# Transformer layer: causal attention, shared FFN and top-2 routed expert FFN

A Trainium2 kernel in raw Bass, and a series of changes to it. Each change is traced through the code, then its result is given.

The kernel takes eight batches of 512 tokens through layer norm, block-causal attention, a second layer norm, a shared FFN and an FFN of eight experts with two per token. In `batch` the five engines overlap the attention of batch `b` with the routing and the shared FFN of batch `b - 1`, and gpsimd scatters each token's row into its two experts' regions of `rows`. Afterwards 28 tiles of 256 rows (`PAIRS`) and 15 blocks of 128 rows (`SINGLES`) are loaded from `rows` by transposing DMAs, multiplied on the tensor engine, and added into `out` by indirect DMAs. Operands are split into a high and a low 16-bit part and multiplied in three passes. Every order between engines comes from counting semaphores such as `gu_mm`, `dn_mm`, `f_h`, `f_lo` and `y_read`, and the eight PSUM banks change hands under those counts.

## The inputs

The reference program's inputs, by name, type and shape:

~~~text
L0_attn_x: float32 [8, 512, 256]
L0_attn_Wq: float32 [256, 256]
L0_attn_Wk: float32 [256, 256]
L0_attn_Wv: float32 [256, 256]
L0_ffn_shared_gate: float32 [512, 256]
L0_ffn_shared_up: float32 [512, 256]
L0_ffn_shared_down: float32 [256, 512]
L0_ffn_gate_w: float32 [8, 256, 512]
L0_ffn_up_w: float32 [8, 256, 512]
L0_ffn_down_w: float32 [8, 512, 256]
L0_ffn_router_w: float32 [8, 256]
L0_ffn_routing_bias: float32 [8]
~~~

## The kernel

This version passes the check below. Parts that the changes do not touch are left out, as marked.

~~~python
from contextlib import ExitStack
import concourse.bass as bass
from concourse import mybir
F32 = mybir.dt.float32
F16 = mybir.dt.float16
BF16 = mybir.dt.bfloat16
I32 = mybir.dt.int32
ALU = mybir.AluOpType
ACT = mybir.ActivationFunctionType
X = mybir.AxisListType.X
ds = bass.ds
P = 128
B, S, D = 8, 512, 256
T = B * S
E, TOPK, I = 8, 2, 512
NB = S // P
KD = D // P
KI = I // P
NP = NB * (NB + 1) // 2
TT = 256
BLOCKS = (TOPK * T - E) // P + E
PAIRS = (TOPK * T // P - E) // 2
SINGLES = BLOCKS - 2 * PAIRS
TAB = PAIRS + SINGLES
EPS = 1e-5
WS = 16.0
NEG = -1e30
FAR = float(1 << 20)
MAT = KD * I
WJ = 3 * MAT
CH = WJ // 4
CHUNKS = 4
REG = T + P
SPARE = E * REG
ROWS = (E + 1) * REG
RW = 2 * D + 2 * (1 + E)
RC = RW // 2
SHARED = T // TT
FFN0 = SHARED + PAIRS
assert PAIRS % 2 == 0 and SINGLES % 4 == 3 and PAIRS // 2 - 1 <= SINGLES
def wait(eng, sem, value):
    if isinstance(value, int) and value <= 0:
        return
    eng.wait_ge(sem, value)
def gate(eng, sem, value, passed):
    if isinstance(value, int) and value <= 0:
        return
    eng.wait_ge(sem, value)
    eng.sem_inc(passed, 1)
class Chain:
    def __init__(self, eng, sem, per, run):
        self.eng, self.sem, self.per, self.run, self.k = eng, sem, per, run, 0
# ... lines 53 to 57 left out
    def last(self):
        self.eng.wait_ge(self.sem, self.run * self.per + self.k)
def build(nc, x, wq_t, wk_t, wv, w_all, router, bias, out):
    with ExitStack() as ctx:
        ctx.enter_context(nc.allow_low_precision(reason="sums of whole numbers below 2^24, written as int32"))
        def sb(name, width, dt):
            return ctx.enter_context(nc.sbuf_tensor(name, [P, width], dt))
        def sem(name):
            return ctx.enter_context(nc.semaphore(name))
        rows = nc.dram_tensor("rows", [ROWS, RC], I32, kind="Internal").ap()
# ... lines 68 to 135 left out
        bank = [ctx.enter_context(nc.psum_tensor(f"bank{i}", [P, 512], F32)) for i in range(8)]
        YB = (bank[4], bank[5])
        G, U, Y = [bank[0], bank[2]], [bank[1], bank[3]], bank[4]
        PT0, PT1, PT2 = bank[5], bank[6], bank[7]
        T_BANK, V_BANK, S_BANK, PV_BANK = (PT0, PT1), (PT2, U[1]), (G[1], PT0, PT1, PT2), (PT1, PT2)
        PX_BANK = PT0
# ... lines 142 to 179 left out
        rows_in = sem("rows_in")
        cnt_mm = sem("cnt_mm")
        tab, tab2 = sem("tab"), sem("tab2")
        tio_rdy = sem("tio_rdy")
        gu_mm = sem("gu_mm")
        f_tanh, f_sg, f_h, f_hi, f_lo = sem("f_tanh"), sem("f_sg"), sem("f_h"), sem("f_hi"), sem("f_lo")
        dn_mm = sem("dn_mm")
        y_read = sem("y_read")
        xt_in = [sem("xt_in0"), sem("xt_in1")]
        xb_in = [sem(f"xb_in{i}") for i in range(4)]
        ax_in = [sem("ax_in0"), sem("ax_in1")]
        aux_b_in, now_put = sem("aux_b_in"), sem("now_put")
        ht_in = [sem("ht_in0"), sem("ht_in1")]
        y_out = sem("y_out")
        out_done = sem("out_done")
        sp_past, pool_past, dve_past, act_past = (sem(f"{n}_past") for n in ("sp", "pool", "dve", "act"))
        R_STEPS = 13
        LN1_STEPS, LN2_STEPS = 7, 6
        T_STEPS, T2_STEPS = 19, 16
        ZERO_ROWS, ROWS_PER = 16, TOPK * NB * 16
        R_MASK = 7
        AW = 2 * (1 + E)
        def at(q):
            return q * (q + 1) // 2
        P32_AT, PHL_AT = (0, P, 4 * P, 0), (0, 8 * P, 2 * P, 8 * P)
        def blk(t3):
            return t3.rearrange("p (n d) -> p n d", n=NB)
        def w_ap(j, part, off, n):
            return w[:, ds(j * (2 * WJ) + (part * WJ + off), n)]
        PASSES = ((0, 0), (0, 1), (1, 0))
        block = ctx.enter_context(nc.Block())
        @block.sync
        def _(sp):
# ... lines 213 to 223 left out
            def w_load(chunk, slot):
                gate(sp, w_lo, chunk - 1, sp_past)
                sp.dma_start(wst[:, slot * CH:(slot + 1) * CH],
                             w_all[:, ds(chunk * CH, CH)]).then_inc(w_in[slot], 16)
            w_load(0, 0)
            w_load(1, 1)
            def x_load(b, done):
                sp.dma_start(blk(x1[:, b * NB * D:(b + 1) * NB * D]),
                             x[b * S:(b + 1) * S, :].rearrange("(n p) d -> p n d", p=P)).then_inc(done, 16)
# ... lines 233 to 243 left out
            def out_base(b):
                gate(sp, y_read, 2 * b + 2, sp_past)
                sp.dma_start(out[ds(b * S, S), :].rearrange("(n p) d -> p n d", p=P),
                             blk(x1[:, ds(b * (NB * D), NB * D)])).then_inc(out_done, 16)
            def xn2_transpose(b, par, last=False):
                if last:
                    sp.wait_ge(s_mm, NB * B)
# ... lines 251 to 258 left out
                sp.dma_start(xrow[par][:, :].rearrange("p (n c) -> p n c", n=NB)[:, :, 0:2 * D],
                             xnrow[:, :].rearrange("p (n c) -> p n c", n=NB)).then_inc(xrow_in, 16)
            def batch(b, par, first=False, final=False):
                g = b * CHUNKS + CHUNKS
                for q in range(NB):
                    part = slice(2 * P * at(q), 2 * P * at(q + 1))
                    gate(sp, pv_mm, 2 * b, sp_past)
                    gate(sp, p_lo, NB * b + q + 1, sp_past)
                    sp.dma_start_transpose(ptr[:, part].rearrange("p (n r) -> p n r", r=P),
                                           phl[:, PHL_AT[q]:PHL_AT[q] + 2 * P * (q + 1)]).then_inc(pt_in[q], 16)
                if first:
                    xn_transpose(1)
                w_load(g, 0)
                w_load(g + 1, 1)
                if first:
                    for later in (2, 3, 4):
                        x_load(later, x_early)
                elif par and not final:
                    sp.dma_start(blk(x1[:, ds(b * (NB * D // 2) + 9 * (NB * D // 2), NB * D)]),
                                 x[ds(b * (S // 2) + 9 * (S // 2), S), :].rearrange("(n p) d -> p n d", p=P)
                                 ).then_inc(x_late, 16)
                if not first and not final:
                    xn_transpose(b + 1)
                w_load(g + 2, 0)
                w_load(g + 3, 1)
                if first:
                    sp.wait_ge(rows_in, ZERO_ROWS)
                xn2_transpose(b, par, last=final)
                if not first:
                    out_base(b - 1)
# ... lines 289 to 292 left out
            batch(B - 1, (B - 1) % 2, final=True)
            def free_rows(read):
                gate(sp, gu_mm, read, sp_past)
            def free_aux(used):
                gate(sp, y_out, used, sp_past)
            def load_tile(n, slot, read, used):
                row = sp.value_load(start_tab[0:1, ds(n, 1)], min_val=0, max_val=ROWS - TT)
                free_rows(read)
                sp.dma_start_transpose(
                    xt[:, slot * 4 * TT:(slot + 1) * 4 * TT].rearrange("p (c r) -> p c r", r=TT),
                    rows[ds(row, TT), 0:D].bitcast(F16)).then_inc(xt_in[slot], 16)
                free_aux(used)
                sp.dma_start(aux[:, slot * AW:(slot + 1) * AW].rearrange("p (a c) -> p a c", a=2),
                             rows[ds(row, TT), D:RC].rearrange("(a p) c -> p a c", p=P)
                             ).then_inc(ax_in[slot], 16)
            def load_block(b, q):
                row = sp.value_load(start_tab[0:1, ds(b + PAIRS, 1)], min_val=0, max_val=ROWS - P)
                if isinstance(b, int) and b < 4:
                    free_rows(2 * FFN0 - 2 + 2 * (q // 2))
                else:
                    free_rows(b + (2 * FFN0 - 3))
                sp.dma_start_transpose(
                    xt[:, q * 4 * P:(q + 1) * 4 * P].rearrange("p (c r) -> p c r", r=P),
                    rows[ds(row, P), 0:D].bitcast(F16)).then_inc(xb_in[q], 16)
            def h_transpose(b, slot):
                if not isinstance(b, int) or b > 1:
                    gate(sp, dn_mm, b + (2 * FFN0 - 1), sp_past)
                gate(sp, f_lo, b + (2 * FFN0 + 1), sp_past)
                sp.dma_start_transpose(
                    ht[:, slot * 8 * P:(slot + 1) * 8 * P].rearrange("p (c r) -> p c r", r=P),
                    h[:, slot * 4 * TT:(slot + 1) * 4 * TT]).then_inc(ht_in[slot], 16)
            sp.wait_ge(tab, T_STEPS)
            sp.wait_ge(rows_in, ZERO_ROWS + B * ROWS_PER)
            load_tile(0, 0, 2 * SHARED - 4, 0)
            load_tile(1, 1, 2 * SHARED - 4, 0)
            out_base(B - 1)
            with sp.Fori(2, PAIRS, 2) as n:
                for s in range(2):
                    load_tile(n + s, s, n * 2 + (2 * SHARED - 2 + 2 * s), n * 32 - (32 - 32 * s))
            sp.wait_ge(tab2, T2_STEPS)
            for b in range(4):
                load_block(b, b)
            for b in range(3):
                h_transpose(b, b % 2)
                load_block(b + 4, b)
            with sp.Fori(0, SINGLES // 4 - 1) as i:
                for s in range(3, 7):
                    h_transpose(i * 4 + s, s % 2)
                    load_block(i * 4 + (s + 4), s % 4)
            for b in range(SINGLES - 4, SINGLES):
                h_transpose(b, b % 2)
            sp.wait_ge(y_out, 32 * PAIRS + 16 * SINGLES)
        @block.gpsimd
        def _(pool):
            cc = nc.gpsimd
            steps = [0]
            def const(ins):
                ins.then_inc(c_rdy, 1)
                steps[0] += 1
            def const_wait():
                pool.wait_ge(c_rdy, steps[0])
            const(cc.iota(tokidx[:, :], pattern=[[P, B * NB]], base=0, channel_multiplier=1))
            pool.wait_ge(c_dve, 1)
            cc.iota(xrow[0][:, 0:RW].bitcast(I32)[:, D:D + 1], pattern=[[0, 1]], base=T,
                    channel_multiplier=1).then_inc(c_pad, 1)
# ... lines 358 to 376 left out
            def rstd_of(i, lns, steps, run, rdy):
                pool.wait_ge(lns, run * steps + 6)
                cc.tensor_tensor(rstd[i][:, :], ve[i][:, :], halves[:, :], ALU.pow).then_inc(rdy, 1)
            def xn_low(b):
                pool.wait_ge(xn_hi, b + 1)
                cc.tensor_tensor(xnrow[:, :].rearrange("p (n c) -> p n c", n=NB)[:, :, D:2 * D], blk(xn32[:, :]),
                                 xnrow[:, :].rearrange("p (n c) -> p n c", n=NB)[:, :, 0:D],
                                 ALU.subtract).then_inc(xn_lo, 1)
            def w_low(g, slot, j, c):
                gate(pool, w_hi, g + 1, pool_past)
                cc.tensor_tensor(w[:, ds(j * (2 * WJ) + (WJ + c * CH), CH)], wst[:, slot * CH:(slot + 1) * CH],
                                 w[:, ds(j * (2 * WJ) + c * CH, CH)], ALU.subtract).then_inc(w_lo, 1)
            def put_idx(b, par):
                if par == 0:
                    pool.wait_ge(rows_in, ZERO_ROWS)
                cc.tensor_copy(xrow[par][:, :].bitcast(I32).rearrange("p (n c) -> p n c", n=NB)[:, :, D],
                               tokidx[:, ds(b * NB, NB)]).then_inc(idx_put, 1)
            def scatter(b, par, k):
                gate(pool, sidx_rdy, b + 1, pool_past)
                gate(pool, xrow_in, b * 16 + 16, pool_past)
                gate(pool, idx_put, b + 1, pool_past)
                for n in range(NB):
                    cc.indirect_dma_start(
                        rows, bass.IndirectOffsetOnAxis(ap=sidx[:, k * NB + n:k * NB + n + 1], axis=0),
                        xrow[par][:, n * RW:(n + 1) * RW].bitcast(I32), None).then_inc(rows_in, 16)
            rstd_of(0, ln1, LN1_STEPS, 0, rstd1_rdy)
            pool.wait_ge(xn_put, 1)
            rstd_of(0, ln1, LN1_STEPS, 1, rstd1_rdy)
            for c in range(2):
                w_low(c, c, 0, c)
            pool.wait_ge(c_dve, 1)
            pool.wait_ge(c_pad, 1)
            cc.dma_start(rows.rearrange("(e r) c -> r e c", e=E + 1)[0:P],
                         xrow[0][:, 0:RW].bitcast(I32).unsqueeze(1).to_broadcast([P, E + 1, RC])
                         ).then_inc(rows_in, 16)
            def batch(b, par, first=False, final=False):
                g = b * CHUNKS + CHUNKS
                if first:
                    xn_low(1)
                w_low(g - 2, 0, b, 2)
                if not first and not final:
                    rstd_of(0, ln1, LN1_STEPS, b + 1, rstd1_rdy)
                w_low(g - 1, 1, b, 3)
                if not first and not final:
                    xn_low(b + 1)
                if first:
                    rstd_of(1, ln2, LN2_STEPS, b, rstd2_rdy)
                w_low(g, 0, b + 1, 0)
                w_low(g + 1, 1, b + 1, 1)
                if not first:
                    put_idx(b - 1, 1 - par)
                    rstd_of(1, ln2, LN2_STEPS, b, rstd2_rdy)
                    for k in range(TOPK):
                        scatter(b - 1, 1 - par, k)
            batch(0, 0, first=True)
            with pool.Fori(1, B - 2, 2) as b:
                for s in range(2):
                    batch(b + s, (1 + s) % 2)
            batch(B - 1, (B - 1) % 2, final=True)
            w_low(E * CHUNKS + 2, 0, E, 2)
            w_low(E * CHUNKS + 3, 1, E, 3)
            for q in range(NB):
                pool.wait_ge(pt_in[q], 16 * B)
            cc.iota(tio.rearrange("p (t e) -> p t e", t=PAIRS), pattern=[[1, PAIRS], [0, E]],
                    base=0, channel_multiplier=0, **imp).then_inc(tio_rdy, 1)
            put_idx(B - 1, (B - 1) % 2)
            for k in range(TOPK):
                scatter(B - 1, (B - 1) % 2, k)
            def y_add(n, slot, cnt):
                gate(pool, y_read, n + (SHARED + 1), pool_past)
                gate(pool, ax_in[slot], cnt, pool_past)
                gate(pool, y_out, n * 32, pool_past)
                for a in range(2):
                    cc.indirect_dma_start(
                        out, bass.IndirectOffsetOnAxis(
                            ap=aux[:, slot * AW + a * (1 + E):slot * AW + a * (1 + E) + 1], axis=0),
                        ysb[:, (slot * 2 + a) * D:(slot * 2 + a + 1) * D], None,
                        compute_op=ALU.add).then_inc(y_out, 16)
            def load_aux(b):
                row = pool.value_load(start_tab[0:1, ds(b + PAIRS, 1)], min_val=0, max_val=ROWS - P)
                cc.dma_start(aux_b[:, ds(b * (1 + E), 1 + E)],
                             rows[ds(row, P), D:RC].bitcast(F32)).then_inc(aux_b_in, 16)
            def y_add_block(b, slot):
                now = aux[:, slot * AW:slot * AW + 1]
                cc.tensor_copy(now, aux_b[:, :].bitcast(I32)[:, ds(b * (1 + E), 1)]).then_inc(now_put, 1)
                gate(pool, now_put, b + 1, pool_past)
                gate(pool, y_read, b + (FFN0 + 1), pool_past)
                gate(pool, y_out, b * 16 + 32 * PAIRS, pool_past)
                cc.indirect_dma_start(
                    out, bass.IndirectOffsetOnAxis(ap=now, axis=0),
                    ysb[:, slot * 2 * D:(slot * 2 + 1) * D], None, compute_op=ALU.add).then_inc(y_out, 16)
            pool.wait_ge(out_done, 16 * B)
            pool.wait_ge(dump_in, 16)
            y_add(0, 0, 16)
            pool.wait_ge(tab2, T2_STEPS)
            with pool.Fori(1, PAIRS // 2) as i:
                y_add(i * 2 - 1, 1, i * 16)
                load_aux(i - 1)
                y_add(i * 2, 0, i * 16 + 16)
            for b in range(PAIRS // 2 - 1, SINGLES):
                load_aux(b)
            y_add(PAIRS - 1, 1, 8 * PAIRS)
            pool.wait_ge(aux_b_in, 16 * SINGLES)
            with pool.Fori(0, SINGLES - 1, 2) as b:
                for s in range(2):
                    y_add_block(b + s, s)
            y_add_block(SINGLES - 1, 0)
        @block.scalar
        def _(act):
            a = nc.scalar
            def copy(o, i, scale=1.0):
                return a.activation(o, i, ACT.Copy, scale=scale)
            def w_split(g, slot, cnt, j, c):
# ... lines 490 to 492 left out
                gate(act, w_scaled, g + 1, act_past)
                copy(w[:, ds(j * (2 * WJ) + c * CH, CH)], piece).then_inc(w_hi, 1)
            def xn_normalise(b):
                gate(act, ln1, b * LN1_STEPS + LN1_STEPS, act_past)
# ... lines 497 to 520 left out
            for c in range(2):
                w_split(c, c, 16, 0, c)
            def ffn_half(t, half, inline=False):
                tanh(t, half, inline)
                split_h(t, half, inline)
            def tanh(t, half, inline=False):
                act.wait_ge(gu_mm, t * 2 + half + 1)
                if not inline:
                    act.wait_ge(f_lo, t * 2 - 2 + half + 1)
                a.activation(th[:, half * 512:(half + 1) * 512], G[half][:, :], ACT.Tanh,
                             scale=0.5 / WS).then_inc(f_tanh, 1)
            def split_h(t, half, inline=False):
                act.wait_ge(f_h, t * 2 + half + 1)
                if not inline:
                    act.wait_ge(dn_mm, t * 2 - 2 + half + 1)
                copy(h[:, half * 512:(half + 1) * 512], th[:, half * 512:(half + 1) * 512]).then_inc(f_hi, 1)
            def xn2_high(b, par, h2):
                if h2 == 0:
                    act.wait_ge(xnt_in, 16 * B if isinstance(b, int) and b == B - 1 else 16 * b + 32)
                act.wait_ge(xn2_put, NB * b + 2 * h2 + 2)
                copy(xnrow[:, :].rearrange("p (n c) -> p n c", n=NB)[:, 2 * h2:2 * h2 + 2, 0:D],
                     blk(xn32[:, :])[:, 2 * h2:2 * h2 + 2]).then_inc(xn2_hi, 1)
            def batch(b, par, first=False, final=False):
                for m in range(KD):
                    act.wait_ge(t_mm, KD * b + m + 1)
# ... lines 546 to 559 left out
                for q in range(NB):
# ... lines 561 to 579 left out
                    else:
                        wait(act, pt_in[3 if q == 1 else q], 16 * b)
                    copy(phl[:, PHL_AT[q]:PHL_AT[q] + n], p32[:, P32_AT[q]:P32_AT[q] + n]).then_inc(p_hi, 1)
                if not first:
# ... lines 584 to 616 left out
            def y_copy(n, slot, cnt, free):
# ... lines 618 to 625 left out
                ins.then_inc(y_read, 1)
            def tile(n, before=None):
                ffn_half(n + SHARED, 0)
                if before is not None:
                    y_copy(n - 1, *before)
                ffn_half(n + SHARED, 1)
            def block_h(b, slot):
                act.wait_ge(gu_mm, b + (2 * FFN0 + 1))
                act.wait_ge(f_lo, b + (2 * FFN0 - 1))
                a.activation(th[:, slot * 512:(slot + 1) * 512], G[slot][:, :], ACT.Tanh,
                             scale=0.5 / WS).then_inc(f_tanh, 1)
                act.wait_ge(f_h, b + (2 * FFN0 + 1))
                if isinstance(b, int) and b < 2:
                    act.wait_ge(dn_mm, 2 * FFN0)
                else:
                    act.wait_ge(ht_in[slot], b * 8 - 8 * slot)
                copy(h[:, slot * 1024:slot * 1024 + 512], th[:, slot * 512:(slot + 1) * 512]).then_inc(f_hi, 1)
            def y_copy_block(b, slot):
# ... lines 644 to 649 left out
                a.activation(ysb[:, slot * 2 * D:(slot * 2 + 1) * D], YB[slot][:, 0:D], ACT.Copy,
                             scale=aux_b[:, ds(j + b * (1 + E), 1)]).then_inc(y_read, 1)
            act.wait_ge(tab, T_STEPS)
            tile(0)
# ... lines 654 to 659 left out
            tile(n, ((n - 1) % 2, 16 * ((n - 1) // 2 + 1), 32 * (n - 2)))
            act.wait_ge(tab2, T2_STEPS)
            y_copy(n, 1, 8 * PAIRS, 32 * (n - 1))
            block_h(0, 0)
            block_h(1, 1)
            act.wait_ge(aux_b_in, 16 * SINGLES)
            block_h(2, 0)
            y_copy_block(0, 0)
# ... lines 668 to 674 left out
        def _(dve):
# ... lines 676 to 679 left out
            d.memset(cumh[:, :], 0.0).then_inc(c_dve, 1)
            def low(o, full, hi, scale=None):
                if scale is None:
                    return d.tensor_tensor(o, full, hi, ALU.subtract)
                return d.scalar_tensor_tensor(out=o, in0=full, scalar=scale, in1=hi, op0=ALU.mult, op1=ALU.subtract)
            def stats_of(i, lns, steps, run, src, chain=None):
                c = Chain(dve, lns, steps, run)
                for n in range(NB):
                    ins = d.bn_stats(stats[:, 6 * n:6 * n + 6], src(n))
                c.then(ins)
                aggregate(i, c)
                return c
# ... lines 692 to 702 left out
            def x_of(b):
                return lambda i: x1[:, ds(b * (NB * D) + i * D, D)]
# ... lines 705 to 765 left out
            def places(r):
                dve.wait_ge(px_mm, r + 1)
                d.tensor_tensor(pos[:, :], PX_BANK[:, 0:NB * E], base[:, :], ALU.add).then_inc(px_dve, 1)
                d.tensor_copy(cumh[:, :], cum[:, :]).then_inc(px_dve, 1)
            def row_numbers(r):
                dve.wait_ge(px_dve, r * 3 + 2)
                d.tensor_tensor(pm[:, :].rearrange("p (k m) -> p k m", k=TOPK),
                                pos[:, :].unsqueeze(1).to_broadcast([P, TOPK, NB * E]),
                                one_hot[:, :].rearrange("p (k m) -> p k m", k=TOPK), ALU.mult).then_inc(px_dve, 1)
                dve.wait_ge(px_dve, r * 3 + 3)
                dve.wait_ge(rows_in, ROWS_PER * r + ZERO_ROWS)
                d.tensor_reduce(sidx[:, :], b3(pm), X, ALU.add).then_inc(sidx_rdy, 1)
            def ffn_half(t, half):
                h_of(t * 2 + half + 1, half)
            def h_of(count, half):
# ... lines 781 to 788 left out
                return tb
            def ffn_low(t, half):
                tb = th[:, half * 512:(half + 1) * 512]
                dve.wait_ge(f_hi, t * 2 + half + 1)
                low(h[:, (2 + half) * 512:(3 + half) * 512], tb, h[:, half * 512:(half + 1) * 512]).then_inc(f_lo, 1)
            def add_shared(t, blk0):
                dve.wait_ge(dn_mm, t * 2 + 2)
                o = x1[:, ds(blk0 * D, 2 * D)]
                d.scalar_tensor_tensor(out=o, in0=Y[:, :], scalar=1.0 / WS, in1=o, op0=ALU.mult,
                                       op1=ALU.add).then_inc(y_read, 1)
            def ln2_put(b, h2):
                if h2 == 0:
                    dve.wait_ge(xn_lo, b + 2 if not isinstance(b, int) or b < B - 1 else B)
                    dve.wait_ge(rstd2_rdy, b + 1)
                for i in (2 * h2, 2 * h2 + 1):
                    d.tensor_scalar(xn32[:, i * D:(i + 1) * D], x_of(b)(i), mv[1][:, 2 * i:2 * i + 1],
                                    rstd[1][:, i:i + 1], ALU.subtract, ALU.mult).then_inc(xn2_put, 1)
            def ln2_low(b, par, h2):
                dve.wait_ge(xn2_hi, 2 * b + h2 + 1)
                r0 = xnrow[:, :].rearrange("p (n c) -> p n c", n=NB)[:, 2 * h2:2 * h2 + 2]
                low(r0[:, :, D:2 * D], blk(xn32[:, :])[:, 2 * h2:2 * h2 + 2], r0[:, :, 0:D]).then_inc(xn2_lo, 1)
            def batch(b, par, first=False, final=False):
# ... lines 811 to 841 left out
                p_low(NB - 1)
                if not first and not final:
                    shift_of(b + 1, c1)
                if not first:
                    ffn_low(ta, 0)
                    ffn_half(ta, 1)
                    chain = route(b - 1)
                    one_hots(b - 1, chain)
                    ffn_low(ta, 1)
                    ffn_half(tb, 0)
                dve.wait_ge(s_exp, NB * b + NB)
                d.tensor_scalar(s16[:, :], sums[:, :], WS, None, ALU.mult).then_inc(sum_dve, 1)
                dve.wait_ge(sum_dve, 2 * b + 1)
                d.reciprocal(rs[:, :], s16[:, :]).then_inc(sum_dve, 1)
                if not first:
                    ffn_half(tb, 1)
                    weights(b - 1, 1 - par, chain)
                    places(b - 1)
                dve.wait_ge(sum_dve, 2 * b + 2)
                for h2 in range(2):
                    dve.wait_ge(pv_mm, 2 * b + h2 + 1)
                    for q in (2 * h2, 2 * h2 + 1):
                        o = x1[:, ds(b * (NB * D) + q * D, D)]
                        d.scalar_tensor_tensor(out=o, in0=PV_BANK[h2][:, (q % 2) * D:(q % 2 + 1) * D],
                                               scalar=rs[:, q:q + 1], in1=o, op0=ALU.mult,
                                               op1=ALU.add).then_inc(x1_put, 1)
                def second_products():
                    ffn_low(tb, 0)
                    add_shared(ta, b * NB - NB)
                    ffn_low(tb, 1)
                if not first and not final:
                    second_products()
                gate(dve, x1_put, NB * b + NB, dve_past)
                stats_of(1, ln2, LN2_STEPS, b, x_of(b))
                if final:
                    second_products()
                if not first:
                    row_numbers(b - 1)
                for h2 in range(2):
                    ln2_put(b, h2)
                for h2 in range(2):
                    ln2_low(b, par, h2)
                if not first:
                    add_shared(tb, b * NB - (NB - 2))
            batch(0, 0, first=True)
            dve.wait_ge(x_early, 48)
            with dve.Fori(1, B - 2, 2) as b:
                for s in range(2):
                    if s == 1:
                        gate(dve, x_late, b * 8 + 8, dve_past)
                    batch(b + s, (1 + s) % 2)
            batch(B - 1, (B - 1) % 2, final=True)
            read_logits(B - 1, PT0)
            chain = route(B - 1)
# ... lines 896 to 903 left out
            CF, INC, PREV, VAL, TMP, ONE, STEP, NBL, BASE, USED = (r_(i) for i in range(10))
            CNT = PT2[0:1, 0:E]
# ... lines 906 to 954 left out
            table_of_singles()
            def tile(n, shared_before=False):
                t = n + SHARED
                ffn_half(t, 0)
                if shared_before:
                    add_shared(SHARED - 1, T // P - 2)
                ffn_low(t, 0)
                ffn_half(t, 1)
                ffn_low(t, 1)
# ... lines 964 to 977 left out
        def _(pe):
# ... lines 979 to 988 left out
            xn24 = xn2t[:, :].rearrange("p (n c r) -> p n c r", n=NB, r=P)
            def gate_up(t, half, j, moving, shape3, covered=False):
                if not covered:
                    pe.wait_ge(f_h, t * 2 - 2 + half + 1)
                for m, o in enumerate((G[half], U[half])):
                    for i in range(2):
                        dst = o[:, i * TT:(i + 1) * TT]
                        if shape3:
                            dst = dst.rearrange("p (n r) -> p n r", r=P)
                        cnt = 0
                        for k in range(KD):
                            for ws, ms in PASSES:
                                ins = mm(dst, w_ap(j, ws, m * MAT + k * I + (2 * half + i) * P, P),
                                         moving(ms * KD + k), start=(cnt == 0), stop=(cnt == 3 * KD - 1))
                                cnt += 1
                ins.then_inc(gu_mm, 1)
            def down(t, j, covered=False):
                if not covered:
                    pe.wait_ge(y_read, t)
                cnt = 0
                for half in range(2):
                    pe.wait_ge(f_lo, t * 2 + half + 1)
                    for i in (2 * half, 2 * half + 1):
                        for hs, ws in PASSES:
                            for a in range(2):
                                ins = mm(Y[:, a * D:(a + 1) * D],
                                         h[:, (hs * KI + i) * TT + a * P:(hs * KI + i) * TT + (a + 1) * P],
                                         w_ap(j, ws, 2 * MAT + i * D, D), start=(cnt == 0),
                                         stop=(cnt == 6 * KI - 1), skip_group_check=True)
                                cnt += 1
                    ins.then_inc(dn_mm, 1)
            def logits(r, last=False):
                pe.wait_ge(xn2t_in, r * 32 + 32)
                src, o = (xn4, PT0) if last else (xn24, Y)
# ... lines 1023 to 1030 left out
                ins.then_inc(lg_mm, 1)
            def prefix(r):
                pe.wait_ge(r_dve, r * R_STEPS + R_MASK)
                mm(PX_BANK[:, 0:NB * E], tri[:, :], mask[:, :], start=True, stop=False)
                for i in range(NB - 1):
                    n = NB - 1 - i
                    mm(PX_BANK[:, (i + 1) * E:NB * E].rearrange("p (n e) -> p n e", e=E), ones[:, :],
                       mask[:, i * E:(i + 1) * E].unsqueeze(1).to_broadcast([P, n, E]),
                       start=False, stop=False)
                mm(PX_BANK[:, 0:NB * E].rearrange("p (n e) -> p n e", e=E), ones[:, :],
                   cumh[:, :].unsqueeze(1).to_broadcast([P, NB, E]), start=False, stop=True).then_inc(px_mm, 1)
            def pv(b):
                off = 0
                for q in range(NB):
                    pe.wait_ge(pt_in[q], b * 16 + 16)
                    cnt, total = 0, 3 * (q + 1)
                    for kb in range(q + 1):
                        for ps, vs in PASSES:
                            ins = mm(PV_BANK[q // 2][:, (q % 2) * D:(q % 2 + 1) * D],
                                     ptr[:, off + (ps * (q + 1) + kb) * P:off + (ps * (q + 1) + kb + 1) * P],
                                     v[:, (vs * NB + kb) * D:(vs * NB + kb + 1) * D],
                                     start=(cnt == 0), stop=(cnt == total - 1))
                            cnt += 1
                    off += 2 * (q + 1) * P
                    if q % 2:
                        ins.then_inc(pv_mm, 1)
            def half_batch(src4, i):
                return lambda c: src4[:, 2 * i:2 * i + 2, c, :]
            def batch(b, first=False, final=False):
                pe.wait_ge(xnt_in, b * 16 + 16)
                wait(pe, x1_put, NB * b - 2)
                for m in range(KD):
                    cnt = 0
                    for k in range(KD):
                        for ws, ms in PASSES:
                            ins = mm(T_BANK[m][:, :].rearrange("p (n r) -> p n r", r=P),
                                     wm[:, (ws * KD + k) * D + m * P:(ws * KD + k) * D + (m + 1) * P],
                                     xn4[:, :, ms * KD + k, :], start=(cnt == 0), stop=(cnt == 3 * KD - 1))
                            cnt += 1
                    ins.then_inc(t_mm, 1)
                for m in range(2):
                    if m == 0:
                        wait(pe, x1_put, NB * b)
                    for i in range(2):
                        cnt = 0
                        for k in range(KD):
                            for xs, ws in PASSES:
                                ins = mm(V_BANK[m][:, i * D:(i + 1) * D], xn4[:, 2 * m + i, xs * KD + k, :],
                                         wvs[:, (ws * KD + k) * D:(ws * KD + k + 1) * D],
                                         start=(cnt == 0), stop=(cnt == 3 * KD - 1))
                                cnt += 1
                    ins.then_inc(v_mm, 1)
                for q in range(NB):
                    o = S_BANK[q]
                    if q == 0:
                        pe.wait_ge(t_lo, KD * b + 2)
                    elif q == 3:
                        pe.wait_ge(v_lo, 2 * b + 1)
                    n = q + 1
                    cnt = 0
                    for k in range(KD):
                        for ts, ms in PASSES:
                            lhs = tt[:, (ts * KD + k) * S + q * P:(ts * KD + k) * S + (q + 1) * P]
                            mm(o[:, 0:n * P].rearrange("p (n r) -> p n r", r=P), lhs,
                               xn4[:, 0:n, ms * KD + k, :], start=(cnt == 0), stop=(cnt == 3 * KD - 1))
                            cnt += 1
                    mm(o[:, q * P:n * P], ident[:, :], maskb[:, :], start=False, stop=True,
                       skip_group_check=True).then_inc(s_mm, 1)
                if not first:
                    logits(b - 1)
                    pe.wait_ge(w_lo, CHUNKS)
                    ta, tb = 2 * b - 2, 2 * b - 1
                    gate_up(ta, 0, 0, half_batch(xn24, 0), True, covered=True)
                    pe.wait_ge(v_lo, 2 * b + 2)
                    pe.wait_ge(s_exp, NB * b + 1)
                    gate_up(ta, 1, 0, half_batch(xn24, 0), True, covered=True)
                    gate_up(tb, 0, 0, half_batch(xn24, 1), True)
                    gate_up(tb, 1, 0, half_batch(xn24, 1), True)
                    pe.wait_ge(s_exp, NB * b + 2)
                    prefix(b - 1)
                pe.wait_ge(v_lo, 2 * b + 2)
                pe.wait_ge(s_exp, NB * b + 4)
                pv(b)
                if not first:
                    down(ta, 0, covered=True)
                    down(tb, 0)
            batch(0, first=True)
            with pe.Fori(1, B - 1) as b:
                batch(b)
            batch(B - 1, final=True)
            pe.wait_ge(x1_put, NB * B)
            logits(B - 1, last=True)
            ta, tb = SHARED - 2, SHARED - 1
            gate_up(ta, 0, 0, half_batch(xn4, 0), True)
            prefix(B - 1)
            gate_up(ta, 1, 0, half_batch(xn4, 0), True)
            pe.wait_ge(px_dve, 3 * B)
            mm(PT2[:, 0:E], ones[:, :], cumh[:, :], start=True, stop=True).then_inc(cnt_mm, 1)
            gate_up(tb, 0, 0, half_batch(xn4, 1), True)
            down(ta, 0)
            gate_up(tb, 1, 0, half_batch(xn4, 1), True)
            def expert(entry):
                return pe.value_load(w_tab[0:1, ds(entry, 1)], min_val=0, max_val=E)
            def block_gate_up(b, q, before):
                slot = q % 2
                j = expert(b + PAIRS)
                pe.wait_ge(xb_in[q], before * 16 + 16)
                pe.wait_ge(f_h, b + (2 * FFN0 - 1))
                for m, o in enumerate((G[slot], U[slot])):
                    cnt = 0
                    for k in range(KD):
                        for xs, ws in PASSES:
                            c = q * 4 + xs * KD + k
                            ins = mm(o[:, :], xt[:, c * P:(c + 1) * P], w_ap(j, ws, m * MAT + k * I, I),
                                     start=(cnt == 0), stop=(cnt == 3 * KD - 1))
                            cnt += 1
                ins.then_inc(gu_mm, 1)
            def block_down(b, slot):
                j = expert(b + PAIRS)
                pe.wait_ge(ht_in[slot], b * 8 + (16 - 8 * slot))
                pe.wait_ge(y_read, FFN0 if isinstance(b, int) and b == 0 else b + (FFN0 - 1))
                cnt = 0
                for i in range(KI):
                    for hs, ws in PASSES:
                        c = slot * 8 + hs * KI + i
                        ins = mm(YB[slot][:, 0:D], ht[:, c * P:(c + 1) * P], w_ap(j, ws, 2 * MAT + i * D, D),
                                 start=(cnt == 0), stop=(cnt == 3 * KI - 1))
                        cnt += 1
                ins.then_inc(dn_mm, 1)
            def tile(n, slot, cnt, j, j_before):
                t = n + SHARED
                moving = lambda c: xt[:, (slot * 4 + c) * TT:(slot * 4 + c + 1) * TT]
                pe.wait_ge(xt_in[slot], cnt)
                gate_up(t, 0, j, moving, False)
                down(t - 1, expert(n - 1) if j_before is None else j_before)
                gate_up(t, 1, j, moving, False)
            pe.wait_ge(tab, T_STEPS)
            pe.wait_ge(w_lo, (E + 1) * CHUNKS)
            tile(0, 0, 16, expert(0), 0)
            with pe.Fori(1, PAIRS - 1, 2) as n:
                j = expert(n)
                tile(n, 1, n * 8 + 8, j, None)
                j_next = expert(n + 1)
                tile(n + 1, 0, n * 8 + 24, j_next, j)
            tile(PAIRS - 1, 1, 8 * PAIRS, expert(PAIRS - 1), None)
            pe.wait_ge(tab2, T2_STEPS)
            block_gate_up(0, 0, 0)
            down(FFN0 - 1, expert(PAIRS - 1))
            block_gate_up(1, 1, 0)
            block_gate_up(2, 2, 0)
            block_down(0, 0)
            with pe.Fori(0, SINGLES // 4) as i:
                for s in range(4):
                    b = i * 4 + (3 + s)
                    block_gate_up(b, (3 + s) % 4, i if s == 0 else i + 1)
                    block_down(b - 2, (1 + s) % 2)
            for b in range(SINGLES - 2, SINGLES):
                block_down(b, b % 2)
def kernel(**inputs):
    import numpy as np
    import concourse.bacc as bacc
    from concourse.bass_utils import run_bass_kernel_spmd
    g = lambda n: np.asarray(inputs[n])
    nc = bacc.Bacc("TRN2", target_bir_lowering=False, num_devices=1)
    def up(a):
        return a.reshape(KD, P, I).transpose(1, 0, 2).reshape(P, KD * I)
    def down(a):
        return a.reshape(KI, P, D).transpose(1, 0, 2).reshape(P, KI * D)
    cols = [up(g("L0_ffn_shared_gate").T), up(g("L0_ffn_shared_up").T), down(g("L0_ffn_shared_down").T)]
    for e in range(E):
        cols += [up(g("L0_ffn_gate_w")[e]), up(g("L0_ffn_up_w")[e]), down(g("L0_ffn_down_w")[e])]
    arrays = {
        "x": np.ascontiguousarray(g("L0_attn_x").reshape(T, D)),
        "wq_t": np.ascontiguousarray(g("L0_attn_Wq").T),
        "wk_t": np.ascontiguousarray(g("L0_attn_Wk").T),
        "wv": np.ascontiguousarray(g("L0_attn_Wv")),
        "w_all": np.ascontiguousarray(np.concatenate(cols, axis=1)),
        "router": np.ascontiguousarray(g("L0_ffn_router_w").T),
        "bias": np.ascontiguousarray(g("L0_ffn_routing_bias")),
    }
    aps = {n: nc.dram_tensor(n, a.shape, F32, kind="ExternalInput").ap() for n, a in arrays.items()}
    out = nc.dram_tensor("out", (T + P, D), F32, kind="ExternalOutput").ap()
    build(nc, **aps, out=out)
    r = run_bass_kernel_spmd(nc, [arrays], core_ids=[0])
    return r.results[0]["out"][:T].reshape(B, S, D)
~~~

## The check

Each version is built for the chip and then run in the instruction-level simulator with its race detector on. The run must end, and the outputs must be finite and agree with the reference within bounds. A version can fail by a data race (a PSUM bank conflict among them), a semaphore race, a deadlock, NaN or inf, wrong values, a read of memory that it has not written, or a refusal by the build. The simulator fills memory that was never written with NaN and refuses most reads of bytes that still belong to an earlier tile.

## Change 1, to the kernel above

~~~diff
--- before.py
+++ after.py
@@ -37,7 +37,7 @@
 RC = RW // 2
 SHARED = T // TT
 FFN0 = SHARED + PAIRS
-assert PAIRS % 2 == 0 and SINGLES % 4 == 3 and PAIRS // 2 - 1 <= SINGLES
+assert PAIRS % 2 == 0 and SINGLES % 2 == 1
 def wait(eng, sem, value):
     if isinstance(value, int) and value <= 0:
         return
@@ -186,7 +186,6 @@
         dn_mm = sem("dn_mm")
         y_read = sem("y_read")
         xt_in = [sem("xt_in0"), sem("xt_in1")]
-        xb_in = [sem(f"xb_in{i}") for i in range(4)]
         ax_in = [sem("ax_in0"), sem("ax_in1")]
         aux_b_in, now_put = sem("aux_b_in"), sem("now_put")
         ht_in = [sem("ht_in0"), sem("ht_in1")]
@@ -305,15 +304,16 @@
                 sp.dma_start(aux[:, slot * AW:(slot + 1) * AW].rearrange("p (a c) -> p a c", a=2),
                              rows[ds(row, TT), D:RC].rearrange("(a p) c -> p a c", p=P)
                              ).then_inc(ax_in[slot], 16)
-            def load_block(b, q):
+            def load_block(b, slot):
                 row = sp.value_load(start_tab[0:1, ds(b + PAIRS, 1)], min_val=0, max_val=ROWS - P)
-                if isinstance(b, int) and b < 4:
-                    free_rows(2 * FFN0 - 2 + 2 * (q // 2))
-                else:
-                    free_rows(b + (2 * FFN0 - 3))
+                free_rows(b + (2 * FFN0 - 1))
                 sp.dma_start_transpose(
-                    xt[:, q * 4 * P:(q + 1) * 4 * P].rearrange("p (c r) -> p c r", r=P),
-                    rows[ds(row, P), 0:D].bitcast(F16)).then_inc(xb_in[q], 16)
+                    xt[:, slot * 4 * TT:slot * 4 * TT + 4 * P].rearrange("p (c r) -> p c r", r=P),
+                    rows[ds(row, P), 0:D].bitcast(F16)).then_inc(xt_in[slot], 16)
+            def load_aux(b):
+                row = sp.value_load(start_tab[0:1, ds(b + PAIRS, 1)], min_val=0, max_val=ROWS - P)
+                sp.dma_start(aux_b[:, ds(b * (1 + E), 1 + E)],
+                             rows[ds(row, P), D:RC].bitcast(F32)).then_inc(aux_b_in, 16)
             def h_transpose(b, slot):
                 if not isinstance(b, int) or b > 1:
                     gate(sp, dn_mm, b + (2 * FFN0 - 1), sp_past)
@@ -330,16 +330,19 @@
                 for s in range(2):
                     load_tile(n + s, s, n * 2 + (2 * SHARED - 2 + 2 * s), n * 32 - (32 - 32 * s))
             sp.wait_ge(tab2, T2_STEPS)
-            for b in range(4):
-                load_block(b, b)
-            for b in range(3):
-                h_transpose(b, b % 2)
-                load_block(b + 4, b)
-            with sp.Fori(0, SINGLES // 4 - 1) as i:
-                for s in range(3, 7):
-                    h_transpose(i * 4 + s, s % 2)
-                    load_block(i * 4 + (s + 4), s % 4)
-            for b in range(SINGLES - 4, SINGLES):
+            load_block(0, 0)
+            load_block(1, 1)
+            with sp.Fori(0, SINGLES) as b:
+                load_aux(b)
+            for b in range(2):
+                load_block(b + 2, b)
+                h_transpose(b, b)
+            with sp.Fori(2, SINGLES - 3, 2) as b:
+                for s in range(2):
+                    load_block(b + (2 + s), s)
+                    h_transpose(b + s, s)
+            load_block(SINGLES - 1, 0)
+            for b in range(SINGLES - 3, SINGLES):
                 h_transpose(b, b % 2)
             sp.wait_ge(y_out, 32 * PAIRS + 16 * SINGLES)
         @block.gpsimd
@@ -452,10 +455,6 @@
                             ap=aux[:, slot * AW + a * (1 + E):slot * AW + a * (1 + E) + 1], axis=0),
                         ysb[:, (slot * 2 + a) * D:(slot * 2 + a + 1) * D], None,
                         compute_op=ALU.add).then_inc(y_out, 16)
-            def load_aux(b):
-                row = pool.value_load(start_tab[0:1, ds(b + PAIRS, 1)], min_val=0, max_val=ROWS - P)
-                cc.dma_start(aux_b[:, ds(b * (1 + E), 1 + E)],
-                             rows[ds(row, P), D:RC].bitcast(F32)).then_inc(aux_b_in, 16)
             def y_add_block(b, slot):
                 now = aux[:, slot * AW:slot * AW + 1]
                 cc.tensor_copy(now, aux_b[:, :].bitcast(I32)[:, ds(b * (1 + E), 1)]).then_inc(now_put, 1)
@@ -468,13 +467,9 @@
             pool.wait_ge(out_done, 16 * B)
             pool.wait_ge(dump_in, 16)
             y_add(0, 0, 16)
-            pool.wait_ge(tab2, T2_STEPS)
-            with pool.Fori(1, PAIRS // 2) as i:
-                y_add(i * 2 - 1, 1, i * 16)
-                load_aux(i - 1)
-                y_add(i * 2, 0, i * 16 + 16)
-            for b in range(PAIRS // 2 - 1, SINGLES):
-                load_aux(b)
+            with pool.Fori(1, PAIRS - 1, 2) as n:
+                for s in range(2):
+                    y_add(n + s, (1 + s) % 2, n * 8 + (8 + 16 * s))
             y_add(PAIRS - 1, 1, 8 * PAIRS)
             pool.wait_ge(aux_b_in, 16 * SINGLES)
             with pool.Fori(0, SINGLES - 1, 2) as b:
@@ -1131,16 +1126,15 @@
             gate_up(tb, 1, 0, half_batch(xn4, 1), True)
             def expert(entry):
                 return pe.value_load(w_tab[0:1, ds(entry, 1)], min_val=0, max_val=E)
-            def block_gate_up(b, q, before):
-                slot = q % 2
+            def block_gate_up(b, slot):
                 j = expert(b + PAIRS)
-                pe.wait_ge(xb_in[q], before * 16 + 16)
+                pe.wait_ge(xt_in[slot], b * 8 + (8 * PAIRS + 16 - 8 * slot))
                 pe.wait_ge(f_h, b + (2 * FFN0 - 1))
                 for m, o in enumerate((G[slot], U[slot])):
                     cnt = 0
                     for k in range(KD):
                         for xs, ws in PASSES:
-                            c = q * 4 + xs * KD + k
+                            c = slot * 8 + xs * KD + k
                             ins = mm(o[:, :], xt[:, c * P:(c + 1) * P], w_ap(j, ws, m * MAT + k * I, I),
                                      start=(cnt == 0), stop=(cnt == 3 * KD - 1))
                             cnt += 1
@@ -1174,16 +1168,15 @@
                 tile(n + 1, 0, n * 8 + 24, j_next, j)
             tile(PAIRS - 1, 1, 8 * PAIRS, expert(PAIRS - 1), None)
             pe.wait_ge(tab2, T2_STEPS)
-            block_gate_up(0, 0, 0)
+            block_gate_up(0, 0)
             down(FFN0 - 1, expert(PAIRS - 1))
-            block_gate_up(1, 1, 0)
-            block_gate_up(2, 2, 0)
+            block_gate_up(1, 1)
+            block_gate_up(2, 0)
             block_down(0, 0)
-            with pe.Fori(0, SINGLES // 4) as i:
-                for s in range(4):
-                    b = i * 4 + (3 + s)
-                    block_gate_up(b, (3 + s) % 4, i if s == 0 else i + 1)
-                    block_down(b - 2, (1 + s) % 2)
+            with pe.Fori(3, SINGLES, 2) as b:
+                for s in range(2):
+                    block_gate_up(b + s, 1 - s)
+                    block_down(b + (s - 2), 1 - s)
             for b in range(SINGLES - 2, SINGLES):
                 block_down(b, b % 2)
 def kernel(**inputs):
~~~

Single blocks are loaded into the two tile slots of `xt` under `xt_in` instead of four quarters under `xb_in`, and `load_aux` moves from the gpsimd queue to the sync queue. Two things are to be checked: whether `free_rows` in `load_block` covers the last read of each `xt` slot, and whether the bytes of `aux_b` are free when the sync queue starts `load_aux`.

The 44 tiles bring `gu_mm` to 88. Slot 0 of `xt` is last read by tile 42 (`gu_mm` 86), slot 1 by tile 43 (88). `load_block(b, slot)` waits for b + 87: 87 for block 0, 88 for block 1, and from block 2 on exactly the count that `block_gate_up(b - 2)`, the slot's last reader, raises. The load fills 512 columns from `slot * 1024`, and `c = slot * 8 + xs * KD + k` reads those same columns. Fourteen tile loads per slot leave `xt_in` at 224, and the waits ask for 240, 240, 256 and so on, one load more each.

The sync queue reaches `load_aux(0)` behind `tab2` and `load_block(1, 1)`, hence behind `gu_mm` 88. Ahead of that matmul `down(42)` waited for `y_read` 42, and the last `load_tile` waited for `y_out` 832. The gpsimd queue had begun to fill `aux_b` behind `tab2`, `y_read` 18 and `y_out` 32, so the new start is later than all of these. Both readers, `y_copy_block` and `y_add_block`, stand behind `aux_b_in` 240, which is all fifteen DMAs.

Verdict: it passes the check.

Result: the version passed the check.

## Change 2, on top of change 1

~~~diff
--- before.py
+++ after.py
@@ -1171,13 +1171,12 @@
             block_gate_up(0, 0)
             down(FFN0 - 1, expert(PAIRS - 1))
             block_gate_up(1, 1)
-            block_gate_up(2, 0)
-            block_down(0, 0)
-            with pe.Fori(3, SINGLES, 2) as b:
+            with pe.Fori(2, SINGLES - 1, 2) as b:
                 for s in range(2):
-                    block_gate_up(b + s, 1 - s)
-                    block_down(b + (s - 2), 1 - s)
-            for b in range(SINGLES - 2, SINGLES):
+                    block_gate_up(b + s, s)
+                    block_down(b + (s - 2), s)
+            block_gate_up(SINGLES - 1, 0)
+            for b in range(SINGLES - 3, SINGLES):
                 block_down(b, b % 2)
 def kernel(**inputs):
     import numpy as np
~~~

The tensor engine's loop over single blocks now starts at block 2, takes in `block_down(0, 0)`, and leaves the last `block_gate_up` behind it. Two things are to be checked: whether `block_gate_up` and `block_down` keep their order, slots and `xt_in` and `ht_in` counts, and whether the first `block_down` writes `YB[0]` only after the last pair tile's `Y` has been read.

The loop `pe.Fori(2, SINGLES - 1, 2)` makes six trips, b = 2 to 12. They issue `block_gate_up` for blocks 2 to 13, each followed by `block_down` of the block two lower, 0 to 11. Then come `block_gate_up(14, 0)` and the downs of 12, 13 and 14, which is the old sequence. With b even, slot `s` is the block's parity. The `xt_in` wait is 8b + 240, or 256 for block 2, and the `ht_in` wait is 8b, or 16 for block 0.

`block_down(0)` now receives a loop value, so `isinstance(b, int) and b == 0` is false and its `y_read` wait is 43, where 44 counts the copy of tile 27 out of `Y`. `YB[0]` and `Y` are both `bank[4]`. The call also waits for `ht_in[0]` 16, from `h_transpose(0, 0)` behind `f_lo` 89. That is block 0's low part, which `low` takes as full minus high, so the copy into `h` in `block_h(0, 0)` precedes it. The scalar stream calls `y_copy` of tile 27 before `block_h(0, 0)`, and the Trainium skill's PSUM page states that ScalarE's queue is strict FIFO. `bank[4]` is read before it is overwritten.

Verdict: it passes the check.

Result: the version passed the check.

## Change 3, to the kernel above

~~~diff
--- before.py
+++ after.py
@@ -1140,7 +1140,7 @@
                     cnt = 0
                     for k in range(KD):
                         for xs, ws in PASSES:
-                            c = q * 4 + xs * KD + k
+                            c = slot * 8 + xs * KD + k
                             ins = mm(o[:, :], xt[:, c * P:(c + 1) * P], w_ap(j, ws, m * MAT + k * I, I),
                                      start=(cnt == 0), stop=(cnt == 3 * KD - 1))
                             cnt += 1
~~~

In `block_gate_up` the column group of `xt` used as the stationary operand is computed from `slot * 8` instead of `q * 4`. Two things are to be checked: whether the columns read for block `b` are those that `load_block(b, q)` fills under `xb_in[q]`, and whether the `free_rows` waits in `load_block` cover the last read of the columns they overwrite.

`load_block(b, q)` fills `xt[:, q * 4 * P:(q + 1) * 4 * P]`, 512 columns from 512q, and raises `xb_in[q]`. `block_gate_up(1, 1, 0)` has q = 1 and slot = 1 and waits for `xb_in[1]` 16. Its first column group is now 1 * 8 = 8, so it reads columns 1024 to 1535, which is the quarter of q = 2. That quarter is written by `load_block(2, 2)`, which waits only for `gu_mm` 88 and signals `xb_in[2]`. The tensor queue first waits on `xb_in[2]` in `block_gate_up(2, 2, 0)`, a later call. The matmul into `G[1]` therefore reads columns that a DMA may still be writing, and they hold block 2's rows, not block 1's.

`load_block(b, q)` for b of 4 and more waits for `gu_mm` b + 85, which is the count of block b - 4 as the quarter's reader. Block 2, on slot 0, now reads quarter 0 and raises 91, while `load_block(4, 0)` waits only for 89. This is a second fault, but `block_gate_up(2, 2, 0)` follows `block_gate_up(1, 1, 0)` on the tensor queue, so the unordered read of block 1 is met first.

Verdict: it fails with a data race.

Result: the version failed with a data race.

~~~text
RaceCondition: Single-core race (core 0)
READ(xn2t) without proper synchronization with prior op WRITE(xn2t) that updates xb_in2 to 16, but this READ only waited on xb_in2 >= 0. The prior op is SDMA packets on HWDGE queue of SP (qSPDynamicHW) engines 0,1,2,3,4,5,6,7,8,9,10,11,12,13,14,15 (#180 on engine 0).
Prior Instruction I-571 :  SP DmaTransposeAnt out=[dt.float16@xn2t_set+1024:[[2048, 128], [128, 4], [1, 128]]] in=[dt.float16@rows_set:R[SP_tmp_569][[530, 128], [1, 512]]] tile_src_rows=16 tile_src_cols=128  update:S[xb_in2]+=16
Current Instruction I-6004 :  PE Matmult out=[dt.float32@bank2_set:[[512, 128], [1, 512]]] in=[dt.float16@w_set:R[PE_tmp_6002][[55296, 128], [1, 512]], dt.float16@xn2t_set+1024:[[2048, 128], [1, 128]]] start_tensor_calc=True stop_tensor_calc=False tile_size=(128, 128) tile_position=(0, 0) 
~~~
